# A change to a kernel

A Trainium2 kernel in raw Bass. Each change is traced through the code before it is run; then its result is given, and at the end why.

## The inputs

From the reference program:

~~~python
kernel_name = 'mk_flamingo_gated_d2_seqx_r8_9a874c'
~~~

The reference program's inputs, by name, type and shape:

~~~text
x: float32 [16, 64, 256]
ctx_512: float32 [16, 64, 64]
g_xattn: float32 [2]
g_ffn: float32 [2]
L0_ffn_wq_gate: int32 [704, 256]
L0_ffn_s_gate: float32 [704]
L0_ffn_wq_up: int32 [704, 256]
L0_ffn_s_up: float32 [704]
L0_ffn_wq_down: int32 [256, 704]
L0_ffn_s_down: float32 [256]
L1_xattn_Wc: float32 [256, 256]
L1_xattn_bc: float32 [256]
L1_ffn_gate_w: float32 [32, 256]
L1_ffn_w_gate_proj: float32 [32, 96, 256]
L1_ffn_w_up_proj: float32 [32, 96, 256]
L1_ffn_w_down_proj: float32 [32, 256, 96]
~~~

## The kernel

This version passes the check below. Parts that the changes do not touch are left out, as marked.

~~~python
from contextlib import ExitStack
import concourse.bass as bass
from concourse import mybir
ALU = mybir.AluOpType
ACT = mybir.ActivationFunctionType
AX = mybir.AxisListType
F32 = mybir.dt.float32
F32R = mybir.dt.float32r
I32 = mybir.dt.int32
P = 128
DM = 256
KC = DM // P
TT = 8
TOK = TT * P
HT = TT // 2
BATCH = 16
SEQ = 64
KEYS = 64
G = 4
# ... lines 20 to 39 left out
QT = TT // QP
# ... lines 41 to 50 left out
BACK = ((2, 3, 2, 3), (2, 3, 6, 0))
TWO = 12
X_TWO = 2
ALONE = 15
BESIDE = {0: (((0, 15),), ((0, 16),)), 1: (((0, 17),), ()), 2: (((0, 18),), ((0, 19),)), 3: (((0, 20),), ()),
          4: (((0, 21),), ()), 5: (((0, 22),), ()),
          6: (((0, 23),), ((0, 24),)), 7: (((0, 25),), ()), 8: (((0, 26),), ((0, 27),)), 9: (((0, 28),), ()),
          10: (((0, 29),), ()), 11: (((0, 30),), ()),
# ... lines 59 to 70 stand in the diff
    return next(p for p, (a, b) in enumerate(PASS) if a <= s < b)
def first(s):
    return s == PASS[pass_of(s)][0]
def last(s):
    return s + 1 == PASS[pass_of(s)][1]
def tokens(p):
    return slice(p * QTOK, (p + 1) * QTOK) if p < QP else slice((p - QP) * BLK, (p - QP + 1) * BLK)
def tiles(p):
# ... lines 79 to 87 left out
        self.eng, self.sem, self.n = eng, sem, 0
# ... lines 89 to 97 left out
class Attention:
    def __init__(self, layer, kv_heads, vbd, sb, sem):
        self.layer, self.hk = layer, kv_heads
        self.d = DM // G // kv_heads
        self.ns = kv_heads * KEYS
        self.npair = kv_heads // 2
        self.units = 4 if layer == 0 else 2
        self.total = self.units * TT
        self.scale = float(self.d) ** -0.5
        self.vbd = vbd
        n = f"a{layer}_"
        self.kmask = sb(n + "kmask", [P, kv_heads])
# ... lines 110 to 116 stand in the diff
        self.q_split = sem(n + "q_split")
        self.q_transposed = sem(n + "q_transposed")
        self.q_ready = sem(n + "q_ready")
        self.scored = sem(n + "scored")
        self.sub_done = sem(n + "sub_done")
        self.p_ready = sem(n + "p_ready")
        self.pt_done = sem(n + "pt_done")
        self.pts_ready = sem(n + "pts_ready")
        self.av_done = sem(n + "av_done")
        self.y_done = sem(n + "y_done")
        self.x_done = sem(n + "x_done")
        self.xb_ready = sem(n + "xb_ready")
        self.yt_done = sem(n + "yt_done")
# ... lines 130 to 135 stand in the diff
        self.xh_ready = sem(n + "xh_ready")
        self.xl_ready = sem(n + "xl_ready")
        self.chain = sem(n + "chain")
    def tile(self, n):
        return n // self.units
    def values_of(self, pair, b):
        at = (pair * BATCH + b) * VW
        return self.vbd[:, at:at + VW]
    def diagonal(self, half, start, step, n):
        size = BATCH * VW
# ... lines 146 to 172 left out
class Feed:
    def __init__(self, sem):
# ... lines 175 to 186 left out
        self.h_split = sem(n + "h_split")
# ... lines 188 to 206 left out
def build(nc, x_in, ctx_t, ctx_in, g_xattn, g_ffn, w0, s_gate, s_up, s_down, wc_t, bc, gate_t, w1, ident_in,
          kmask0, kmask1, sel_in, out):
    with ExitStack() as stack:
        def sb(name, shape, dt=F32):
            return stack.enter_context(nc.sbuf_tensor(name, shape, dt))
        def sem(name):
            return stack.enter_context(nc.semaphore(name))
        kbd = sb("kbd", [P, RING, 2, 2, 512], F32R)
        vbd0 = sb("vbd0", [P, 4 * BATCH * VW + VPAD])
        vbd1 = sb("vbd1", [P, 2 * BATCH * VW + VPAD])
        A = [Attention(0, 8, vbd0, sb, sem), Attention(1, 4, vbd1, sb, sem)]
        F = Feed(sem)
# ... lines 219 to 221 left out
        ctx_k = sb("ctx_k", [P, BATCH, KEYS])
        kh = sb("kh", [P, BATCH, KEYS], F32R)
        kl = sb("kl", [P, BATCH, KEYS])
        ctx_v = sb("ctx_v", [P, BATCH, 64])
        tg = sb("tg", [P, 4])
        sg = sb("sg", [P, F0])
        su = sb("su", [P, F0])
        sgh = sb("sgh", [P, F0])
        suh = sb("suh", [P, F0])
        sd = sb("sd", [P, KC])
        sdt = sb("sdt", [P, KC])
        wc = sb("wc", [P, KC, DM])
        bcb = sb("bcb", [P, DM])
        gw = sb("gw", [P, KC, EXPERTS])
        gwh = sb("gwh", [P, KC, EXPERTS], F32R)
        gwl = sb("gwl", [P, KC, EXPERTS], F32R)
        neghalf = sb("neghalf", [P, TT])
        one = sb("one", [P, 1])
        stats = sb("stats", [P, TT, 6])
# ... lines 241 to 251 stand in the diff
        qt = sb("qt", [P, 2, 2, G, SEQ], F32R)
        mx = sb("mx", [P, 2, 8])
        dt_ = sb("dt_", [P, 2, 512])
        pt = sb("pt", [P, 2, 512])
        pts = sb("pts", [P, 2, 4, P])
        rc = sb("rc", [P, 2, 16])
        yt = sb("yt", [P, 2, DM])
        yts = sb("yts", [P, KC, P])
        xh = sb("xh", [P, KC, TOK], F32R)
        xl = sb("xl", [P, KC, TOK], F32R)
        wraw = sb("wraw", [P, WRAW, WPACK])
        wrawi = wraw[:].bitcast(I32)
        wf = sb("wf", [P, 2, WPACK])
        wh = sb("wh", [P, SLOTS, WPACK], F32R)
        wl = sb("wl", [P, SLOTS, WPACK], F32R)
        s_t = sb("s_t", [P, 2, BLK])
        t_t = sb("t_t", [P, 2, BLK])
        h_t = sb("h_t", [P, 2, BLK])
# ... lines 270 to 276 stand in the diff
        top = sb("top", [P, HT, TOPK])
        esum = sb("esum", [P, HT])
        sel_raw = ot[0:2 * EXPERTS].rearrange("p k n -> p (k n)")
        sel = sb("sel", [2 * EXPERTS, QUADS * P], F32R)
        wts = sb("wts", [2 * EXPERTS, 2, BLK], F32R)
        bank = [stack.enter_context(nc.psum_tensor(f"bank{i}", [P, 512], F32)) for i in range(8)]
        x_loaded = [sem("x_loaded0"), sem("x_loaded1")]
        k_loaded = [sem("k_loaded0"), sem("k_loaded1")]
        m_loaded = sem("m_loaded")
        v_loaded = sem("v_loaded")
        i_loaded = sem("i_loaded")
        g_loaded = sem("g_loaded")
        w_const = sem("w_const")
        neg_ready = sem("neg_ready")
        tanh_ready = sem("tanh_ready")
        kh_ready = sem("kh_ready")
        kl_ready = sem("kl_ready")
        v_zeroed = [sem("v_zeroed0"), sem("v_zeroed1")]
# ... lines 295 to 300 stand in the diff
            b = slice(2 * t, 2 * t + 2)
            shape = [P, 2, a.hk, KEYS]
            part = kh[:].bitcast(F32) if r == 0 else kl[:]
            slot = (a.layer * TT + t) % RING
            return ops.tensor_tensor(kbd[:, slot, r, :, 0:a.ns].rearrange("p b (h t) -> p b h t", t=KEYS),
                                     part[:, b, :].unsqueeze(2).to_broadcast(shape),
                                     a.kmask[:].unsqueeze(1).unsqueeze(3).to_broadcast(shape), ALU.mult
                                     ).then_inc(ready, 1)
# ... lines 309 to 313 left out
        def _(sp):
# ... lines 315 to 318 left out
            for half in range(2):
                sp.dma_start(ctx_k[64 * half:64 * half + 64, 0:4], kt[:, 0:4]).then_inc(k_loaded[0], 16)
            sp.dma_start(A[0].kmask[:], kmask0).then_inc(m_loaded, 16)
            sp.dma_start(ident[:], ident_in).then_inc(i_loaded, 16)
            for half in range(2):
                sp.dma_start(ctx_k[64 * half:64 * half + 64, 4:BATCH], kt[:, 4:BATCH]).then_inc(k_loaded[1], 16)
            sp.dma_start(x[:, 2:TT, :], x_v[:, 2:TT, :]).then_inc(x_loaded[1], 16)
            for dst, src in ((tg[:, 0:2], g_xattn), (tg[:, 2:4], g_ffn)):
# ... lines 327 to 337 left out
            for dst, src in ((sg[:], s_gate), (su[:], s_up), (sd[:], s_down),
                             (wc[:], wc_t.rearrange("(k p) n -> p k n", p=P)),
                             (bcb[:], bc.rearrange("(a n) -> a n", a=1).to_broadcast([P, DM])),
                             (gw[:], gate_t.rearrange("(k p) n -> p k n", p=P)), (A[1].kmask[:], kmask1)):
                sp.dma_start(dst, src).then_inc(w_const, 16)
            sp.dma_start(sel_raw, sel_in).then_inc(R.sel_loaded, 16)
            def store(t0, t1):
                for t in range(t0, t1):
# ... lines 346 to 348 left out
                if i == LOADS - MC + 12:
                    store(0, HT)
                load(i)
            store(HT, TT)
            sp.wait_ge(stored, 16 * TT)
        @block.gpsimd
        def _(pool):
            ops = nc.gpsimd
# ... lines 357 to 366 stand in the diff
                if t:
                    pool.wait_ge(a.q_transposed, t)
                elif a.layer == 1:
                    pool.wait_ge(A[0].q_transposed, TT)
                ops.tensor_tensor(qs[:, :, 0, :], src, one[:].unsqueeze(2).to_broadcast([P, G, 64]), ALU.mult
                                  ).then_inc(a.qh_ready, 1)
                pool.wait_ge(a.qh_ready, t + 1)
                ops.tensor_tensor(qs[:, :, 1, :], src, qs[:, :, 0, :].bitcast(F32), ALU.subtract
                                  ).then_inc(a.q_split, 1)
            def key_part(a, t, r):
                if a.layer == 1 and t == 0 and r == 0:
                    pool.wait_ge(w_const, 16 * 7)
# ... lines 379 to 381 left out
                elif old >= 0:
                    pool.wait_ge(A[0].scored, A[0].units * (old + 1))
                keys(ops, a, t, r, a.k_ready)
            def w_low(i):
# ... lines 386 to 388 left out
                ops.tensor_tensor(wl[:, slot, :], src, wh[:, slot, :].bitcast(F32), ALU.subtract
                                  ).then_inc(F.w_split, 1)
            def tick0(n):
                a, (t, u) = A[0], divmod(n, 4)
                if u == 0 and t + 2 < TT:
                    key_part(a, t + 2, 0)
                if n == 3:
                    pool.wait_ge(kh_ready, 2)
                    ops.tensor_tensor(kl[:, 8:BATCH], ctx_k[:, 8:BATCH], kh[:, 8:BATCH].bitcast(F32), ALU.subtract
# ... lines 398 to 403 left out
                if u == 2 and 0 <= t - 1 < TT:
                    pool.wait_ge(a.y_done, 2 * t)
                    ops.tensor_tensor(x[:, t - 1, :], x[:, t - 1, :], yt[:, (t - 1) % 2, :], ALU.add).then_inc(a.x_done, 1)
                if u == 3 and 0 <= t - 1 < TT:
                    power2(a, t - 1)
                if u == 3 and t + 2 < TT:
                    q_split(a, t + 2)
# ... lines 411 to 422 stand in the diff
                    b = t0 + t - 2
                    if b >= 2:
                        pool.wait_ge(a.x_done, b - 1)
                    ops.tensor_tensor(xb[:, b % 2, :], x[:, b, :], bcb[:], ALU.add).then_inc(a.xb_ready, 1)
                if u == 1 and t < HT and t0 + t + 2 < TT:
                    for r in range(2):
                        key_part(a, t0 + t + 2, r)
            def tick(k, n):
                tick0(n) if k == 0 else tick1(k - 1, n)
            half = 4 * BATCH * VW // 2
            ops.memset(vbd0[:, half:], 0.0).then_inc(v_zeroed[0], 1)
            ops.memset(one[:], 1.0).then_inc(neg_ready, 1)
            ops.memset(neghalf[:], -0.5).then_inc(neg_ready, 1)
            pool.wait_ge(kh_ready, 1)
            ops.tensor_tensor(kl[:, 0:4], ctx_k[:, 0:4], kh[:, 0:4].bitcast(F32), ALU.subtract).then_inc(kl_ready, 1)
            pool.wait_ge(neg_ready, 2)
            power(A[0], 0, 2)
            q_split(A[0], 0)
            q_split(A[0], 1)
# ... lines 442 to 447 left out
            pool.wait_ge(kh_ready, 2)
            ops.tensor_tensor(kl[:, 4:8], ctx_k[:, 4:8], kh[:, 4:8].bitcast(F32), ALU.subtract).then_inc(kl_ready, 1)
            pool.wait_ge(kl_ready, 2)
            for n in range(ALONE + 1):
                tick0(n)
            for s in range(STEPS):
                if s in START:
                    tick1(START[s], 0)
                for k, n in beside(s, 0):
# ... lines 457 to 462 stand in the diff
                if s == 6:
                    ops.memset(vbd1[:], 0.0).then_inc(v_zeroed[1], 1)
                    pool.wait_ge(v_zeroed[1], 1)
                    value_ones(pool, ops, A[1])
                if s + 2 in START:
                    pool.wait_ge(bcb_ready, 1)
                    t = START[s + 2] * HT
                    power(A[1], t, t + 2)
                    q_split(A[1], t)
                if s + 1 in START:
                    t = START[s + 1] * HT
                    power(A[1], t + 2, t + 4)
                    q_split(A[1], t + 1)
        @block.scalar
        def _(act):
            def copy(dst, src, scale=1.0):
                return nc.scalar.activation(dst, src, ACT.Copy, scale=scale)
            def values(a):
                act.wait_ge(v_zeroed[a.layer], 2 - a.layer)
                for e in range(2):
                    half = slice(64 * e, 64 * e + 64)
                    copy(a.diagonal(half, e * a.d, 2 * a.d, a.d),
                         ctx_v[half].rearrange("p b (j r) -> p j b r", r=2 * a.d)[:, :, :, e * a.d:(e + 1) * a.d],
                         tg[half, 0:1] if a.layer == 0 else 1.0).then_inc(a.v_ready, 1)
            def q_copy(a, t):
                act.wait_ge(a.q_transposed, t + 1)
                if t >= 2:
                    act.wait_ge(a.scored, a.units * (t - 1))
                elif a.layer == 1:
# ... lines 492 to 497 stand in the diff
                    act.wait_ge(a.pt_done, n - 1)
                elif a.layer == 1:
                    act.wait_ge(A[0].pt_done, A[0].total)
                nc.scalar.activation(pt[:, n % 2, :], dt_[:, n % 2, :], ACT.Exp, scale=a.scale).then_inc(a.p_ready, 1)
            def pt_copy(a, n):
                act.wait_ge(a.pt_done, n + 1)
                if n >= 2:
                    act.wait_ge(a.av_done, n - 1)
                elif a.layer == 1:
                    act.wait_ge(A[0].av_done, A[0].total)
                for j in (0, 2):
                    copy(pts[:, n % 2, j:j + 2, :], bank[a.p_bank(n)][:, j * P:(j + 2) * P].rearrange(
                        "p (j c) -> p j c", c=P)).then_inc(a.pts_ready, 1)
            def yt_copy(t):
                a = A[1]
                act.wait_ge(a.yt_done, t + 1)
                if t:
                    act.wait_ge(a.proj_done, t)
                copy(yts[:], bank[a.m_bank(t)][:, 0:DM].rearrange("p (k c) -> p k c", c=P)).then_inc(a.yts_ready, 1)
            def x_high(a, t):
                act.wait_ge(a.xt_done, t + 1)
                if a.layer == 1:
                    act.wait_ge(F.u_done, PASS[t // QT][1])
                copy(xh[:, :, t * P:(t + 1) * P], bank[a.x_bank(t)][:, 0:DM].rearrange("p (k c) -> p k c", c=P)
                     ).then_inc(a.xh_ready, 1)
            def w_float(i):
# ... lines 524 to 526 left out
                nc.scalar.activation(wf[:, i % 2, :], wrawi[:, i % WRAW, :], ACT.Copy, bias=-ZERO_POINT
                                     ).then_inc(F.wf_ready, 1)
            def w_high(i):
# ... lines 530 to 536 left out
                copy(wh[:, slot, :], src).then_inc(F.wh_ready, 1)
            def tick0(n):
                a, (t, u) = A[0], divmod(n, 4)
                if u == 3 and t + 1 < TT:
                    q_copy(a, t + 1)
                if u == 2 and 0 <= t - 2 < TT:
                    x_high(a, t - 2)
                if 0 <= n - 1 < a.total:
                    pt_copy(a, n - 1)
                if n < a.total:
                    exp(a, n)
                if 2 <= n < 2 + 3 * F0 and (n - 2) % 3 == 0:
# ... lines 549 to 554 stand in the diff
                if n == 27:
                    values(A[1])
            def tick1(h, i):
# ... lines 558 to 571 stand in the diff
                c, w = s % F0, width(s)
                act.wait_ge(F.g_done, s + 1)
                if s >= 2:
                    act.wait_ge(F.sg_done, s - 1)
                nc.scalar.activation(s_t[:, s % 2, 0:w], bank[GB][:, 0:w], ACT.Tanh,
                                     scale=sgh[:, c:c + 1] if s < MOE0 else 0.5).then_inc(F.s_ready, 1)
            def round_h(s):
                w = width(s)
                if s < MOE0:
                    act.wait_ge(F.m_done, s + 1)
                else:
                    act.wait_ge(F.h_full, s - MOE0 + 1)
                if s >= 2:
                    act.wait_ge(F.dn_done, s - 1)
                copy(hh[:, s % 2, 0:w], h_t[:, s % 2, 0:w]).then_inc(F.hh_ready, 1)
            def take_out(p):
                act.wait_ge(F.dn_done, PASS[p][1])
                if p:
# ... lines 590 to 595 stand in the diff
                else:
                    copy(ot[:, 0, :], bank[DB[p][0]][:], tg[:, 3:4]).then_inc(F.ot_act, 1)
            def route_exp(h):
                act.wait_ge(R.d_ready, h + 1)
                nc.scalar.activation(ew[:], ew[:], ACT.Exp).then_inc(R.e_ready, 1)
            def route_high(h):
                act.wait_ge(R.wt_done, h + 1)
# ... lines 603 to 610 stand in the diff
            tick0(0)
# ... lines 612 to 620 stand in the diff
                    route_exp(ROUTED.index(s - 1))
                if s in START:
                    tick1(START[s], 0)
                for k, n in beside(s, 0):
                    tick(k, n + 1)
                m = s - MOE0 + PREP
                if 0 <= m < 2 * MC:
                    w_high(F0 + m)
                round_h(s)
                if s and first(s):
                    take_out(pass_of(s) - 1)
                for k, n in beside(s, 1):
# ... lines 633 to 639 stand in the diff
        def _(dve):
            ops = nc.vector
            chains = [Chain(dve, a.chain) for a in A]
            routing = Chain(dve, R.chain)
            def ln_stats(a, t0, t1):
                c = chains[a.layer]
                for t in range(t0, t1):
                    done = c.mark(ops.bn_stats(stats[:, t, :], x[:, t, :]))
                c.wait(done)
# ... lines 649 to 665 stand in the diff
                return chains[a.layer].mark(ops.reduce_max(mx[:, n % 2, :], s, AX.X))
            def shift(a, n, done):
                chains[a.layer].wait(done)
                if n >= 2:
                    dve.wait_ge(a.p_ready, n - 1)
                elif a.layer == 1:
                    dve.wait_ge(A[0].p_ready, A[0].total)
                ops.tensor_tensor(dt_[:, n % 2, :].rearrange("p (h t) -> p h t", t=KEYS),
                                  bank[a.s_bank(n)][:].rearrange("p (h t) -> p h t", t=KEYS),
                                  mx[:, n % 2, :].unsqueeze(2).to_broadcast([P, 8, KEYS]), ALU.subtract
                                  ).then_inc(a.sub_done, 1)
            def normalise(a, t, b2):
# ... lines 678 to 684 left out
                elif b2 == 0 and a.layer == 1:
                    dve.wait_ge(A[0].x_done, TT - 1 + t)
                for g2 in range(2):
                    pi, po = slice(64 * g2, 64 * g2 + 64), slice(64 * b2, 64 * b2 + 64)
                    done = ops.tensor_tensor(
                        yt[po, t % 2].rearrange("p (h i g d) -> p i h g d", h=a.hk, i=2, g=2)[:, :, :, g2, :],
                        o[pi, :, 0:64].rearrange("p i (h d) -> p i h d", d=a.d),
                        rs[pi].unsqueeze(3).to_broadcast([64, 2, a.hk, a.d]), ALU.mult)
                done.then_inc(a.y_done, 1)
            def residual(t):
                a = A[1]
                dve.wait_ge(a.xb_ready, t + 1)
                dve.wait_ge(a.proj_done, t + 1)
                ops.scalar_tensor_tensor(x[:, t, :], bank[a.m_bank(t)][:, 0:DM], tg[:, 1:2], xb[:, t % 2, :],
                                         ALU.mult, ALU.add).then_inc(a.x_done, 1)
            def next_stats(a, t):
                c = chains[a.layer]
# ... lines 702 to 716 stand in the diff
                ops.tensor_tensor(xl[:, :, tok], bank[a.x_bank(t)][:, 0:DM].rearrange("p (k c) -> p k c", c=P),
                                  xh[:, :, tok].bitcast(F32), ALU.subtract).then_inc(a.xl_ready, 1)
            def tick0(n):
                a, (t, u) = A[0], divmod(n, 4)
                if n < a.total:
                    done = maximum(a, n)
                if n < TWO:
# ... lines 724 to 731 stand in the diff
                    ln_stats(a, t + 2, t + 3)
                if u == 2 and 0 <= t - 1 < TT:
                    normalise(a, t - 1, 1)
                if u == 2 and 0 <= t - 2 < TT:
# ... lines 736 to 747 stand in the diff
                    ops.tensor_tensor(gwl[:], gw[:], gwh[:].bitcast(F32), ALU.subtract).then_inc(R.gw_split, 1)
            def tick1(h, i):
# ... lines 750 to 780 stand in the diff
                ops.scalar_tensor_tensor(t_t[:, k, 0:w], s_t[:, k, 0:w], 1.0, bank[GB][:, 0:w], ALU.add, ALU.mult
                                         ).then_inc(F.sg_done, 1)
            def multiply(s):
                k, w = s % 2, width(s)
                dve.wait_ge(F.u_done, s + 1)
# ... lines 786 to 791 stand in the diff
                    ops.tensor_tensor(t_t[:, k, :], bank[UB][:], t_t[:, k, :], ALU.mult).then_inc(F.m_done, 1)
            def weigh(s):
                k = s % 2
                dve.wait_ge(F.m_done, s + 1)
                dve.wait_ge(R.spread_done, (pass_of(s) - QP) * QUADS + quad(s) + 1)
                ops.tensor_tensor(h_t[:, k, :], bank[MASK][:], t_t[:, k, :], ALU.mult).then_inc(F.h_full, 1)
            def split_h(s):
                k, w = s % 2, width(s)
                dve.wait_ge(F.hh_ready, s + 1)
                ops.tensor_tensor(hl[:, k, 0:w], h_t[:, k, 0:w], hh[:, k, 0:w].bitcast(F32), ALU.subtract
                                  ).then_inc(F.h_split, 1)
            def take_out(p):
                dve.wait_ge(F.dn_done, PASS[p][1])
                dve.wait_ge(F.back_done, backs(p))
                ops.tensor_scalar(ot[:, 1, :], bank[DB[p][1]][:], tg[:, 3:4], None, ALU.mult).then_inc(F.ot_dve, 1)
            def add_quarter(p):
                t0, t1 = p * QT, (p + 1) * QT
                dve.wait_ge(F.back_done, t1)
                ops.tensor_tensor(x[:, t0:t1, :], bank[DB[p][0]][:].rearrange("p (t d) -> p t d", d=DM),
                                  x[:, t0:t1, :], ALU.add).then_inc(F.x_done, QT)
# ... lines 812 to 815 left out
            def route(h):
# ... lines 817 to 824 left out
                ops.tensor_tensor(ew[:], lg[:], top[:, :, 0:1].to_broadcast([P, HT, EXPERTS]), ALU.subtract
# ... lines 826 to 830 left out
            def route_norm(h):
                dve.wait_ge(R.e_ready, h + 1)
                routing.link(ops.tensor_tensor(ew[:], ew[:], rep[:], ALU.mult))
                routing.link(ops.reduce_sum(esum[:], ew[:], AX.X))
                routing.link(ops.reciprocal(esum[:], esum[:]))
                ops.scalar_tensor_tensor(ew[:], ew[:], 0.5, esum[:].unsqueeze(2).to_broadcast([P, HT, EXPERTS]),
                                         ALU.mult, ALU.mult).then_inc(R.w_ready, 1)
            def route_low(h):
                dve.wait_ge(R.wt_hi, h + 1)
                ops.tensor_tensor(wts[EXPERTS:2 * EXPERTS, h, :], bank[PB][0:EXPERTS, :],
                                  wts[0:EXPERTS, h, :].bitcast(F32), ALU.subtract).then_inc(R.wt_lo, 1)
            ops.memset(vbd0[:, 0:4 * BATCH * VW // 2], 0.0).then_inc(v_zeroed[0], 1)
            dve.wait_ge(x_loaded[0], 16)
            ln_stats(A[0], 0, 2)
# ... lines 845 to 854 stand in the diff
                if s:
                    split_h(s - 1)
                if s - 2 in ROUTED:
                    route_low(ROUTED.index(s - 2))
                if s in START:
                    tick1(START[s], 0)
                for k, n in beside(s, 0):
                    tick(k, n + 1)
# ... lines 863 to 868 left out
                if s - 1 in ROUTED:
                    route_norm(ROUTED.index(s - 1))
                for k, n in beside(s, 1):
                    tick(k, n + 1)
                if s == PASS[QP + 1][0]:
                    take_out(QP)
                if 0 <= s - PASS[QP + 1][0] - 1 < HT:
                    add_tile(QP, s - PASS[QP + 1][0] - 1)
# ... lines 877 to 886 stand in the diff
            take_out(QP + 1)
            for t in range(HT):
                add_tile(QP + 1, t)
        @block.tensor
        def _(pe):
            def q_transposes(a, t):
                pe.wait_ge(a.q_split, t + 1)
                if t:
# ... lines 895 to 901 left out
                for g in range(G):
# ... lines 903 to 905 left out
            def scores(a, n):
# ... lines 907 to 915 left out
                elif a.layer == 1:
# ... lines 917 to 925 left out
            def p_transposes(a, n):
# ... lines 927 to 929 left out
                elif a.layer == 1:
                    pe.wait_ge(A[0].pts_ready, 2 * A[0].total)
                if a.layer == 1 and n >= 2 * HT:
                    t, u = divmod(n, 2)
# ... lines 934 to 937 left out
                    if u == 1 and t - 2 >= HT:
                        pe.wait_ge(a.yts_ready, t - 1)
# ... lines 940 to 943 left out
            def values(a, n):
# ... lines 945 to 952 left out
                elif n == 0 and a.layer == 1:
# ... lines 954 to 961 left out
            def y_transposes(t):
                a = A[1]
                pe.wait_ge(a.y_done, 2 * (t + 1))
                if t % HT:
                    pe.wait_ge(a.x_done, t)
                pe.wait_ge(a.q_ready, (t // HT + 1) * HT)
                if t >= HT:
                    pe.wait_ge(a.pts_ready, 2 * min(2 * t + 5, a.total))
                for k in range(KC):
                    done = nc.tensor.transpose(bank[a.m_bank(t)][:, k * P:(k + 1) * P], yt[:, t % 2, k * P:(k + 1) * P],
                                               ident[:])
                done.then_inc(a.yt_done, 1)
            def project(t):
                a = A[1]
                pe.wait_ge(a.yts_ready, t + 1)
                if t >= HT:
                    pe.wait_ge(a.pts_ready, 2 * min(2 * t + 6, a.total))
                for k in range(KC):
                    done = nc.tensor.matmul(bank[a.m_bank(t)][:, 0:DM], yts[:, k, :], wc[:, k, :], start=(k == 0),
                                            stop=(k == KC - 1))
                done.then_inc(a.proj_done, 1)
            def x_transposes(a, t):
                pe.wait_ge(a.xm_ready, t + 1)
                if t:
                    pe.wait_ge(a.xl_ready, t)
                if a.layer == 0 and t >= X_TWO:
                    pe.wait_ge(a.q_ready, min(t + 3, TT))
                if a.layer == 1 and t == 0:
                    pe.wait_ge(A[0].xl_ready, TT)
                if a.layer == 1 and t >= HT:
                    pe.wait_ge(a.sub_done, a.total)
                for k in range(KC):
                    done = nc.tensor.transpose(bank[a.x_bank(t)][:, k * P:(k + 1) * P], xm[:, k * P:(k + 1) * P],
                                               ident[:])
                done.then_inc(a.xt_done, 1)
            def logits(t):
                a = A[1]
                pe.wait_ge(a.xl_ready, t + 1)
                end = (t // HT + 1) * HT
                pe.wait_ge(a.yts_ready, min(t + 3, end))
                pe.wait_ge(a.x_done, min(t + 2, end))
                if t >= HT:
                    pe.wait_ge(a.pts_ready, 2 * a.total)
                if t == 0:
                    pe.wait_ge(R.gw_split, 2)
                col = 3 * P + t % HT * EXPERTS
                tok = slice(t * P, (t + 1) * P)
                for k in range(KC):
                    for i, (xs, ws) in enumerate(((xh, gwh), (xh, gwl), (xl, gwh))):
                        done = nc.tensor.matmul(bank[a.m_bank(t)][:, col:col + EXPERTS], xs[:, k, tok], ws[:, k, :],
                                                start=(k == 0 and i == 0), stop=(k == KC - 1 and i == 2))
                if t % HT == HT - 1:
                    done.then_inc(R.logits_done, 1)
            def tick0(n):
                a, (t, u) = A[0], divmod(n, 4)
                if u == 2 and t + 1 < TT:
                    q_transposes(a, t + 1)
                if u == 1 and 0 <= t - 2 < TT:
                    x_transposes(a, t - 2)
                if n + 1 < a.total:
                    scores(a, n + 1)
                if 0 <= n - 2 < a.total:
                    values(a, n - 2)
                if n < a.total:
                    p_transposes(a, n)
            def tick1(h, i):
# ... lines 1028 to 1049 stand in the diff
                nc.tensor.matmul(o, wh[:, slot, w_sl], rh, start=first, stop=False, skip_group_check=reopened)
                nc.tensor.matmul(o, wh[:, slot, w_sl], rl, start=False, stop=False, skip_group_check=reopened)
                return nc.tensor.matmul(o, wl[:, slot, w_sl], rh, start=False, stop=stop, skip_group_check=reopened)
            def slot_of(s):
                return (s % F0 if s < MOE0 else s - MOE0) % SLOTS
            def gate(s):
                p = pass_of(s)
                if s < F0:
                    pe.wait_ge(F.w_split, s + 1)
                elif s >= MOE0:
# ... lines 1060 to 1081 left out
            def down(s):
                p, k, w = pass_of(s), s % 2, width(s)
                pe.wait_ge(F.h_split, s + 1)
# ... lines 1085 to 1134 left out
            for s in range(STEPS):
                gate(s)
                if s in START:
                    scores(A[1], START[s] * 2 * HT)
# ... lines 1139 to 1149 left out
                if s + 1 in START:
                    q_transposes(A[1], START[s + 1] * HT)
# ... lines 1152 to 1156 left out
def kernel(x, ctx_512, g_xattn, g_ffn, L0_ffn_wq_gate, L0_ffn_s_gate, L0_ffn_wq_up, L0_ffn_s_up, L0_ffn_wq_down,
# ... lines 1158 to 1163 left out
    A = np.asarray
# ... lines 1165 to 1180 left out
    ins = {
        "x_in": A(x).reshape(TOK, DM),
        "ctx_t": ctx.transpose(2, 0, 1).reshape(64, BATCH * KEYS),
# ... lines 1184 to 1208 left out
    return r.results[0]["out"].reshape(BATCH, SEQ, DM)
~~~

## The check

Each version is built for the chip and then run in the instruction-level simulator with its race detector on. The run must end, and the outputs must be finite and agree with the reference within bounds. A version can fail by a data race, a semaphore race, a deadlock, NaN or inf, wrong values, a read of memory that it has not written, or a refusal by the build. The simulator fills memory that was never written with NaN and refuses most reads of bytes that still belong to an earlier tile.

## Change 1, to the kernel above

~~~diff
--- before.py
+++ after.py
@@ -59,12 +59,17 @@
           12: (((0, 31),), ((0, 32),)), 13: (((0, 33),), ((0, 34),)), 14: (((1, 0),), ((0, 35),)),
           15: (((1, 1),), ((1, 2), (0, 36))), 16: (((1, 3),), ((1, 4), (0, 37))),
           17: (((1, 5),), ((1, 6), (0, 38))), 18: (((1, 7),), ((1, 8),)), 19: (((1, 9),), ((1, 10),)),
-          20: (((1, 11),), ((1, 12),)), 21: (((1, 13),), ((1, 14),)), 22: (((1, 15),), ((1, 16),))}
+          20: (((1, 11),), ()), 21: (((1, 12),), ()), 22: (((1, 13),), ((1, 14),))}
 BESIDE.update({s: ((), ((2, s - 28),)) for s in range(28, 45)})
 START = {14: 0, 27: 1}
 ROUTED = (22, 44)
 BACK_AT = {7: 0, 13: 1, 19: 2, 25: 3}
 PREP = 3
+LAG = {"y": (4, 5), "project": (5, 6), "residual": (6, 7), "apply": (7, 8), "turn": (7, 9), "split": (8, 10),
+       "logits": (8, 10)}
+def due(stage, h, i):
+    t, odd = divmod(i - LAG[stage][h], 2)
+    return [] if odd or not 0 <= t < HT else [h * HT + t]
 def beside(s, place):
     return BESIDE[s][place] if s in BESIDE else ()
 def pass_of(s):
@@ -110,7 +115,10 @@
         self.k_ready = sem(n + "k_ready")
         self.v_ready = sem(n + "v_ready")
         self.ones_ready = sem(n + "ones_ready")
+        self.mean_ready = sem(n + "mean_ready")
+        self.mean2_ready = sem(n + "mean2_ready")
         self.var_ready = sem(n + "var_ready")
+        self.pow_ready = sem(n + "pow_ready")
         self.rstd_ready = sem(n + "rstd_ready")
         self.xn_ready = sem(n + "xn_ready")
         self.qh_ready = sem(n + "qh_ready")
@@ -130,6 +138,7 @@
         self.yts_ready = sem(n + "yts_ready")
         self.proj_done = sem(n + "proj_done")
         self.var2_ready = sem(n + "var2_ready")
+        self.pow2_ready = sem(n + "pow2_ready")
         self.rstd2_ready = sem(n + "rstd2_ready")
         self.xm_ready = sem(n + "xm_ready")
         self.xt_done = sem(n + "xt_done")
@@ -241,11 +250,15 @@
         mv = sb("mv", [P, TT, 2])
         ve = sb("ve", [P, TT])
         rstd = sb("rstd", [P, TT])
+        nmean = sb("nmean", [P, TT])
+        nmr = sb("nmr", [P, TT])
         xn = sb("xn", [P, DM])
         stats2 = sb("stats2", [P, 6])
         mv2 = sb("mv2", [P, 2])
         ve2 = sb("ve2", [P, 1])
         rstd2 = sb("rstd2", [P, 1])
+        nmean2 = sb("nmean2", [P, 1])
+        nmr2 = sb("nmr2", [P, 1])
         xm = sb("xm", [P, DM])
         xb = sb("xb", [P, 2, DM])
         qs = sb("qs", [P, G, 2, 64], F32R)
@@ -270,7 +283,6 @@
         hh = sb("hh", [P, 2, BLK], F32R)
         hl = sb("hl", [P, 2, BLK], F32R)
         ot = sb("ot", [P, KC, BLK])
-        idle = sb("idle", [P, 1])
         lg = sb("lg", [P, HT, EXPERTS])
         rep = sb("rep", [P, HT, EXPERTS])
         ew = sb("ew", [P, HT, EXPERTS])
@@ -295,6 +307,8 @@
         k0_ready = sem("k0_ready")
         bcb_ready = sem("bcb_ready")
         scales_ready = sem("scales_ready")
+        suh_ready = sem("suh_ready")
+        sdt_ready = sem("sdt_ready")
         stored = sem("stored")
         block = stack.enter_context(nc.Block())
         def keys(ops, a, t, r, ready):
@@ -357,10 +371,17 @@
             def power(a, t0, t1):
                 pool.wait_ge(a.var_ready, t1)
                 ops.tensor_tensor(rstd[:, t0:t1], ve[:, t0:t1], neghalf[:, 0:t1 - t0], ALU.pow
+                                  ).then_inc(a.pow_ready, t1 - t0)
+                pool.wait_ge(a.pow_ready, t1)
+                pool.wait_ge(a.mean_ready, t1)
+                ops.tensor_tensor(nmr[:, t0:t1], nmean[:, t0:t1], rstd[:, t0:t1], ALU.mult
                                   ).then_inc(a.rstd_ready, t1 - t0)
             def power2(a, t):
                 pool.wait_ge(a.var2_ready, t + 1)
-                ops.tensor_tensor(rstd2[:], ve2[:], neghalf[:, 0:1], ALU.pow).then_inc(a.rstd2_ready, 1)
+                ops.tensor_tensor(rstd2[:], ve2[:], neghalf[:, 0:1], ALU.pow).then_inc(a.pow2_ready, 1)
+                pool.wait_ge(a.pow2_ready, t + 1)
+                pool.wait_ge(a.mean2_ready, t + 1)
+                ops.tensor_tensor(nmr2[:], nmean2[:], rstd2[:], ALU.mult).then_inc(a.rstd2_ready, 1)
             def q_split(a, t):
                 src = xn[:].rearrange("p (g d) -> p g d", g=G)
                 pool.wait_ge(a.xn_ready, t + 1)
@@ -411,12 +432,15 @@
                 if t == TT - 1 and u in (1, 3):
                     for r in range(2):
                         key_part(A[1], u // 2, r)
+                if n == 12:
+                    pool.wait_ge(scales_ready, 1)
+                    ops.tensor_tensor(suh[:], sgh[:], su[:], ALU.mult).then_inc(suh_ready, 1)
                 if n >= 4 and (n - 4) % 3 == 0 and (n - 4) // 3 < F0:
                     w_low((n - 4) // 3)
             def tick1(h, i):
                 a, (t, u), t0 = A[1], divmod(i, 2), h * HT
-                if u == 1 and 0 <= t - 3 < HT:
-                    power2(a, t0 + t - 3)
+                for b in due("residual", h, i):
+                    power2(a, b)
                 if u == 0 and t + 2 < HT:
                     q_split(a, t0 + t + 2)
                 if u == 0 and 0 <= t - 2 < HT:
@@ -457,6 +481,7 @@
                     tick(k, n + 1)
                 m = s - MOE0 + PREP - 1
                 if 0 <= m < 2 * MC:
+                    pool.wait_ge(F.h_split, s)
                     w_low(F0 + m)
                 for k, n in beside(s, 1):
                     tick(k, n + 1)
@@ -492,6 +517,29 @@
                     act.wait_ge(A[0].scored, A[0].total)
                 copy(qt[:, t % 2], bank[a.m_bank(t)][:].rearrange("p (g b s) -> p b g s", b=2, s=SEQ)
                      ).then_inc(a.q_ready, 1)
+            def layer_norm(a, t):
+                act.wait_ge(a.rstd_ready, t + 1)
+                if t:
+                    act.wait_ge(a.q_split, t)
+                elif a.layer == 1:
+                    act.wait_ge(A[0].q_split, TT)
+                nc.scalar.activation(xn[:].rearrange("p (g h d) -> p h g d", g=G, d=a.d),
+                                     x[:, t, :].rearrange("p (h g d) -> p h g d", g=G, d=a.d), ACT.Identity,
+                                     bias=nmr[:, t:t + 1], scale=rstd[:, t:t + 1]).then_inc(a.xn_ready, 1)
+            def next_apply(a, t):
+                act.wait_ge(a.rstd2_ready, t + 1)
+                if t:
+                    act.wait_ge(a.xt_done, t)
+                elif a.layer == 1:
+                    act.wait_ge(A[0].xt_done, TT)
+                nc.scalar.activation(xm[:], x[:, t, :], ACT.Identity, bias=nmr2[:], scale=rstd2[:]
+                                     ).then_inc(a.xm_ready, 1)
+            def scales():
+                act.wait_ge(w_const, 16 * 7)
+                act.wait_ge(tanh_ready, 1)
+                copy(sgh[:], sg[:], 0.5).then_inc(scales_ready, 1)
+                copy(sdt[:], sd[:], tg[:, 2:3]).then_inc(sdt_ready, 1)
+                copy(bcb[:], bcb[:], tg[:, 1:2]).then_inc(bcb_ready, 1)
             def exp(a, n):
                 act.wait_ge(a.sub_done, n + 1)
                 if n >= 2:
@@ -549,6 +597,12 @@
                     w_float((n - 2) // 3)
                 if 3 <= n < 3 + 3 * F0 and (n - 3) % 3 == 0:
                     w_high((n - 3) // 3)
+                if u == 0 and 0 <= t - 2 < TT:
+                    next_apply(a, t - 2)
+                if u == 3 and t + 2 < TT:
+                    layer_norm(a, t + 2)
+                if n == 10:
+                    scales()
                 if n == 12:
                     act.wait_ge(R.sel_loaded, 16)
                     copy(sel[:], sel_raw).then_inc(R.sel_ready, 1)
@@ -558,14 +612,18 @@
                 a, (t, u), t0, n = A[1], divmod(i, 2), h * HT, h * HT * 2 + i
                 if u == 1 and t + 1 < HT:
                     q_copy(a, t0 + t + 1)
-                if u == 0 and 0 <= t - 3 < HT:
-                    yt_copy(t0 + t - 3)
-                if u == 0 and 0 <= t - 5 < HT:
-                    x_high(a, t0 + t - 5)
+                for b in due("project", h, i):
+                    yt_copy(b)
+                for b in due("split", h, i):
+                    x_high(a, b)
                 if 0 <= i - 1 < 2 * HT:
                     pt_copy(a, n - 1)
                 if i < 2 * HT:
                     exp(a, n)
+                for b in due("apply", h, i):
+                    next_apply(a, b)
+                if u == 0 and t + 2 < HT:
+                    layer_norm(a, t0 + t + 2)
             def tick(k, n):
                 tick0(n) if k == 0 else tick1(k - 1, n)
             def gate(s):
@@ -590,6 +648,7 @@
                     act.wait_ge(F.back_done, backs(p))
                 if p < QP:
                     act.wait_ge(R.sel_ready, 1)
+                    act.wait_ge(sdt_ready, 1)
                     for h in range(KC):
                         copy(ot[:, h, 0:QTOK], bank[DB[p][h]][:, h * QTOK:(h + 1) * QTOK], sdt[:, h:h + 1]
                              ).then_inc(F.ot_act, 1)
@@ -603,8 +662,8 @@
                 copy(wts[0:EXPERTS, h, :], bank[PB][0:EXPERTS, :]).then_inc(R.wt_hi, 1)
             act.wait_ge(k_loaded[0], 32)
             copy(kh[:, 0:4], ctx_k[:, 0:4]).then_inc(kh_ready, 1)
-            act.wait_ge(k_loaded[1], 32)
-            copy(kh[:, 4:BATCH], ctx_k[:, 4:BATCH]).then_inc(kh_ready, 1)
+            layer_norm(A[0], 0)
+            layer_norm(A[0], 1)
             q_copy(A[0], 0)
             act.wait_ge(g_loaded, 32)
             nc.scalar.activation(tg[:], tg[:], ACT.Tanh).then_inc(tanh_ready, 1)
@@ -612,9 +671,11 @@
             act.wait_ge(tanh_ready, 1)
             act.wait_ge(v_loaded, 32)
             values(A[0])
+            act.wait_ge(k_loaded[1], 32)
+            copy(kh[:, 4:BATCH], ctx_k[:, 4:BATCH]).then_inc(kh_ready, 1)
             for n in range(1, ALONE + 1):
                 tick0(n)
-            act.wait_ge(scales_ready, 4)
+            act.wait_ge(scales_ready, 1)
             for s in range(STEPS):
                 gate(s)
                 if s - 1 in ROUTED:
@@ -633,7 +694,10 @@
                     tick(k, n + 1)
                 if s - 1 in ROUTED:
                     route_high(ROUTED.index(s - 1))
+                if s + 2 in START:
+                    layer_norm(A[1], START[s + 2] * HT)
                 if s + 1 in START:
+                    layer_norm(A[1], START[s + 1] * HT + 1)
                     q_copy(A[1], START[s + 1] * HT)
             take_out(2 + QP - 1)
         @block.vector
@@ -649,17 +713,10 @@
                 for t in range(t0, t1):
                     done = c.mark(ops.bn_aggr(mv[:, t, :], stats[:, t, :]))
                 c.wait(done)
+                ops.tensor_scalar(nmean[:, t0:t1].unsqueeze(2), mv[:, t0:t1, 0:1], -1.0, None, ALU.mult
+                                  ).then_inc(a.mean_ready, t1 - t0)
                 ops.tensor_scalar(ve[:, t0:t1].unsqueeze(2), mv[:, t0:t1, 1:2], EPS, None, ALU.add
                                   ).then_inc(a.var_ready, t1 - t0)
-            def layer_norm(a, t):
-                dve.wait_ge(a.rstd_ready, t + 1)
-                if t:
-                    dve.wait_ge(a.q_split, t)
-                elif a.layer == 1:
-                    dve.wait_ge(A[0].q_split, TT)
-                ops.tensor_scalar(xn[:].rearrange("p (g h d) -> p h g d", g=G, d=a.d),
-                                  x[:, t, :].rearrange("p (h g d) -> p h g d", g=G, d=a.d),
-                                  mv[:, t, 0:1], rstd[:, t:t + 1], ALU.subtract, ALU.mult).then_inc(a.xn_ready, 1)
             def maximum(a, n):
                 dve.wait_ge(a.scored, n + 1)
                 s = bank[a.s_bank(n)][:].rearrange("p (h t) -> p h t", t=KEYS)
@@ -702,15 +759,8 @@
                 dve.wait_ge(a.x_done, t + 1)
                 c.link(ops.bn_stats(stats2[:], x[:, t, :]))
                 c.link(ops.bn_aggr(mv2[:], stats2[:]))
+                ops.tensor_scalar(nmean2[:], mv2[:, 0:1], -1.0, None, ALU.mult).then_inc(a.mean2_ready, 1)
                 ops.tensor_scalar(ve2[:], mv2[:, 1:2], EPS, None, ALU.add).then_inc(a.var2_ready, 1)
-            def next_apply(a, t):
-                dve.wait_ge(a.rstd2_ready, t + 1)
-                if t:
-                    dve.wait_ge(a.xt_done, t)
-                elif a.layer == 1:
-                    dve.wait_ge(A[0].xt_done, TT)
-                ops.tensor_scalar(xm[:], x[:, t, :], mv2[:, 0:1], rstd2[:], ALU.subtract, ALU.mult
-                                  ).then_inc(a.xm_ready, 1)
             def x_low(a, t):
                 dve.wait_ge(a.xh_ready, t + 1)
                 tok = slice(t * P, (t + 1) * P)
@@ -724,8 +774,6 @@
                     shift(a, n, done)
                 if u == 0 and 0 <= t - 1 < TT:
                     normalise(a, t - 1, 0)
-                if u == 0 and 0 <= t - 2 < TT:
-                    next_apply(a, t - 2)
                 if u == 1 and t + 2 < TT:
                     if t == 0:
                         dve.wait_ge(x_loaded[1], 16)
@@ -736,12 +784,8 @@
                     x_low(a, t - 2)
                 if u == 3 and 0 <= t - 1 < TT:
                     next_stats(a, t - 1)
-                if u == 3 and t + 2 < TT:
-                    layer_norm(a, t + 2)
                 if TWO <= n < a.total:
                     shift(a, n, done)
-                if n == 10:
-                    scales()
                 if n == 26:
                     ops.tensor_copy(gwh[:], gw[:]).then_inc(R.gw_split, 1)
                     dve.wait_ge(R.gw_split, 1)
@@ -750,31 +794,18 @@
                 a, (t, u), t0, n = A[1], divmod(i, 2), h * HT, h * HT * 2 + i
                 if i < 2 * HT:
                     done = maximum(a, n)
-                if u == 1 and 0 <= t - 3 < HT:
-                    residual(t0 + t - 3)
+                for b in due("residual", h, i):
+                    residual(b)
                 if 0 <= i - 3 < 2 * HT:
                     normalise(a, (n - 3) // 2, (n - 3) % 2)
-                if u == 1 and 0 <= t - 3 < HT:
-                    next_stats(a, t0 + t - 3)
-                if u == 0 and 0 <= t - 4 < HT:
-                    next_apply(a, t0 + t - 4)
-                if u == 0 and 0 <= t - 5 < HT:
-                    x_low(a, t0 + t - 5)
+                for b in due("residual", h, i):
+                    next_stats(a, b)
+                for b in due("split", h, i):
+                    x_low(a, b)
                 if i < 2 * HT:
                     shift(a, n, done)
-                if u == 0 and t + 2 < HT:
-                    layer_norm(a, t0 + t + 2)
             def tick(k, n):
                 tick0(n) if k == 0 else tick1(k - 1, n)
-            def scales():
-                dve.wait_ge(w_const, 16 * 7)
-                dve.wait_ge(tanh_ready, 1)
-                ops.tensor_scalar(sgh[:], sg[:], 0.5, None, ALU.mult).then_inc(scales_ready, 1)
-                ops.scalar_tensor_tensor(suh[:], sg[:], 0.5, su[:], ALU.mult, ALU.mult).then_inc(scales_ready, 1)
-                ops.tensor_scalar(sdt[:], sd[:], tg[:, 2:3], None, ALU.mult).then_inc(scales_ready, 1)
-                ops.tensor_scalar(bcb[:], bcb[:], tg[:, 1:2], None, ALU.mult).then_inc(bcb_ready, 1)
-                dve.wait_ge(scales_ready, 3)
-                ops.tensor_copy(idle[:], one[:]).then_inc(scales_ready, 1)
             def gate(s):
                 k, w = s % 2, width(s)
                 dve.wait_ge(F.s_ready, s + 1)
@@ -786,6 +817,7 @@
                 dve.wait_ge(F.sg_done, s + 1)
                 if s < MOE0:
                     c = s % F0
+                    dve.wait_ge(suh_ready, 1)
                     ops.scalar_tensor_tensor(h_t[:, k, 0:w], bank[UB][:, 0:w], suh[:, c:c + 1], t_t[:, k, 0:w],
                                              ALU.mult, ALU.mult).then_inc(F.m_done, 1)
                 else:
@@ -845,10 +877,8 @@
             dve.wait_ge(m_loaded, 16)
             dve.wait_ge(kh_ready, 1)
             keys(ops, A[0], 0, 0, k0_ready)
-            layer_norm(A[0], 0)
             dve.wait_ge(kl_ready, 1)
             keys(ops, A[0], 0, 1, k0_ready)
-            layer_norm(A[0], 1)
             for n in range(ALONE + 1):
                 tick0(n)
             for s in range(STEPS):
@@ -877,10 +907,6 @@
                 if s in BACK_AT:
                     dve.wait_ge(F.x_done, backs(BACK_AT[s] + 1))
                     ln_stats(A[1], backs(BACK_AT[s]), backs(BACK_AT[s] + 1))
-                if s + 2 in START:
-                    layer_norm(A[1], START[s + 2] * HT)
-                if s + 1 in START:
-                    layer_norm(A[1], START[s + 1] * HT + 1)
                 if s in ROUTED:
                     route(ROUTED.index(s))
             split_h(STEPS - 1)
@@ -1028,22 +1054,24 @@
                 a, (t, u), t0, n = A[1], divmod(i, 2), h * HT, h * HT * 2 + i
                 if u == 0 and t + 1 < HT:
                     q_transposes(a, t0 + t + 1)
-                if u == 0 and 0 <= t - 5 < HT:
-                    logits(t0 + t - 5)
-                if u == 0 and 0 <= t - 3 < HT:
-                    project(t0 + t - 3)
-                if h == 1 and u == 1 and 0 <= t - 2 < HT:
-                    y_transposes(t0 + t - 2)
-                if u == 1 and 0 <= t - 4 < HT:
-                    x_transposes(a, t0 + t - 4)
+                for b in due("logits", h, i):
+                    logits(b)
+                for b in due("project", h, i):
+                    project(b)
+                if h == 1:
+                    for b in due("y", h, i):
+                        y_transposes(b)
+                for b in due("turn", h, i):
+                    x_transposes(a, b)
                 if i + 1 < 2 * HT:
                     scores(a, n + 1)
                 if 0 <= i - 2 < 2 * HT:
                     values(a, n - 2)
                 if i < 2 * HT:
                     p_transposes(a, n)
-                if h == 0 and u == 1 and 0 <= t - 2 < HT:
-                    y_transposes(t0 + t - 2)
+                if h == 0:
+                    for b in due("y", h, i):
+                        y_transposes(b)
             def tick(k, n):
                 tick0(n) if k == 0 else tick1(k - 1, n)
             def product(o, w_sl, slot, rh, rl, first, stop, reopened=False):
~~~

### Trace

1. The diff, in its order.
- `BESIDE` 20 to 22 thin the layer-1 ticks. `LAG` and `due` replace the fixed offsets of the layer-1 stages.
- New semaphores `mean_ready`, `mean2_ready`, `pow_ready`, `pow2_ready`, `suh_ready`, `sdt_ready`; new SBUF `nmean`, `nmr` [P,8] and `nmean2`, `nmr2` [P,1]; `idle` removed.
- Pool: `power` and `power2` gain a multiply into `nmr`/`nmr2`; `suh` is made at n == 12; `w_low` gains a wait on `F.h_split`.
- ScalarE: takes `layer_norm` (`xn`), `next_apply` (`xm`) and `scales` (`sgh`, `sdt`, `bcb`); the second `kh` copy moves after `values(A[0])`; `tick1` uses `due`.
- VectorE: loses those blocks, gains two negated means and a `suh_ready` wait; `tick1` uses `due`.
- TensorE: `tick1` uses `due` for `logits`, `project`, `y_transposes`, `x_transposes`.

2. Arithmetic of the moved norm. ScalarE computes `func(scale * in + bias)`. With scale = rstd and bias = -mean·rstd this equals (x - mean)·rstd. `nmr` is written after `pool.wait_ge(a.pow_ready, t1)` and `mean_ready`, and read after `rstd_ready`. The Trainium skill allows per-partition pointer operands for scale and bias, so the operands are legal.

3. Start-up. Can ScalarE block in `layer_norm(A[0], 0)`? It needs `rstd_ready` 1. Pool reaches `power(A[0], 0, 2)` after `kh_ready` 1, which ScalarE has already issued, and after VectorE's `ln_stats`. `layer_norm(A[0], 1)` needs `q_split` 1, issued by Pool after `xn_ready` 1. No cycle. The later `kh` copy feeds `kh_ready` 2, for which Pool waits before its tick 0; tick 0 of ScalarE needs `sub_done` 1, whose first keys come from `kh[:, 0:4]`. Some Pool lines there are left out, but the printed ones close without a loop.

4. Scales. `sgh` is written before `scales_ready` 1; Pool reads it after that wait, and `su` has landed because ScalarE first waited `w_const` 112. VectorE waits `suh_ready`, ScalarE waits `sdt_ready`. Closed.

5. Layer-0 reuse of `rstd2` and `nmr2`. Pool's `power2(t)` may overwrite them only after ScalarE's `next_apply(t-1)`. `power2(t)` waits on `next_stats(t)` at u == 3. VectorE ran `x_low(t-1)` at u == 2 before it, which waits on `xh_ready`, then `xt_done`, then `xm_ready` of t-1. Ordered.

6. Layer-1 schedule on TensorE, h = 0, from `LAG` and `due`:
- y: `i - 4 = 2t`, so tiles 0,1,2,3 at i = 4,6,8,10
- project: i = 5,7,9,11
- turn: i = 7,9,11,13
- logits: i = 8,10,12,14

Early stages: `y_transposes(0)` at i = 4 waits `y_done` 2, which comes from VectorE's `normalise(0, 1)` at its i = 4. It also waits `q_ready` 4, from ScalarE's `q_copy(3)` at i = 5, which needs `q_transposes(3)`, placed at the head of TensorE's i = 4. `project(0)` at i = 5 waits `yts_ready` 1 from `yt_copy(0)`. These advance, as far as the printed lines go.

7. The i = 8 tick of TensorE, h = 0, in code order. `due("logits", 0, 8)`: `divmod(0, 2)` gives tile 0, so `logits(0)` comes first. `due("project", 0, 8)` is odd, so empty. The turn list is empty. `i + 1 < 8` is false; `values(a, 6)` runs; `p_transposes` does not. At the end, `due("y", 0, 8)`: `divmod(4, 2)` gives tile 2, so `y_transposes(2)` is last.

What does `logits(0)` wait for? Its body is untouched by the diff: `end = 4`, then `pe.wait_ge(a.yts_ready, min(t + 3, end))`, which is `yts_ready >= 3`.

8. Who raises `yts_ready` to 3? The only increment is in `yt_copy`, one per call. `yt_copy(0)` and `yt_copy(1)` follow the project lag, at ScalarE's i = 5 and 7, giving 2. The third is `yt_copy(2)` at ScalarE's i = 9. It opens with `act.wait_ge(a.yt_done, t + 1)`, so `yt_done >= 3`. The only increment of `yt_done` is `done.then_inc(a.yt_done, 1)` in `y_transposes`, and the third comes from `y_transposes(2)`. By step 7 that call stands after `logits(0)` in the same TensorE tick.

So TensorE waits at `logits(0)` for `yts_ready` 3; ScalarE waits for `yt_done` 3; the instruction that would give it stands behind TensorE's wait. Semaphore waits hold the instruction stream, and TensorE's pull-ahead window moves only LDWEIGHTS, so the transposes cannot overtake.

9. Could a different mapping of `BESIDE` to TensorE ticks undo this? Some TensorE loop lines are left out. Both calls are inside one `tick1(0, 8)`, so their order does not depend on where that tick is placed. Before the change, `logits` ran at `t - 5`, i = 10 for tile 0, while `y_transposes(2)` ran at u == 1 with t - 2 = 2, i = 9. The third transpose was then already issued, so the constant 3 agreed with the passing code. The new gap of logits minus y is 4 ticks, exactly two tiles, and the y call is last in the tick.

10. Half h = 1: logits for tile b at i = 2b + 10, y for b + 2 at i = 2b + 9. The wait there is satisfiable, so the cycle belongs to h = 0 only.

11. Remaining place: layer-1 reuse of `rstd2`/`nmr2`, h = 0. VectorE's `next_stats(b+1)` at i = 2b + 8 precedes `x_low(b)` in the same tick. For b = 0 and 1, `normalise` at i = 8 and 10 plausibly follows `values(5)` and `values(7)`, which stand after the x transposes on TensorE (its wait is left out). For b = 2, i = 12 has no `normalise`; `residual(3)` waits on `project(3)`, which precedes `x_transposes(2)` at i = 11. No printed wait then orders Pool's `power2(3)` write after ScalarE's `next_apply(2)` read. A race is possible there, but only at i = 12, past the stop at i = 8.

12. Weighing. The cycle of steps 7 and 8 holds on every schedule and is met first: `logits(0)` needs the third `yt_copy`, which needs `y_transposes(2)` queued behind it. The possible race of step 11 lies beyond it. The forecast is a deadlock in the first half of layer 1.

Verdict before the run: it deadlocks (chance of passing: 3 in 100).

### Result

The version deadlocked.

~~~text
DeadlockException: Deadlock detected!
simulate(): machine quiescent with 7 timeline(s) still parked — deadlock:
  Core 0: PE waits for ACT, ACT waits for PE.
  Core 0: PE is stuck at I-4504 (EventSemaphore, just before kernel.py:1037): a1_yts_ready (Sem156) is 2 and must be >= 3. ACT I-1258 (Activation, kernel.py:504) would add 1, but comes 1 instruction after I-1257, where ACT is stuck; 5 more instructions would add to it.
  Core 0: ACT is stuck at I-1257 (EventSemaphore, just before kernel.py:504): a1_yt_done (Sem155) is 2 and must be >= 3. PE I-4522 (Matmult, kernel.py:997) would add 1, but comes 14 instructions after I-4504, where PE is stuck; 5 more instructions would add to it.
  Core 0: SP is stuck at I-88 (DMACopy, kernel.py:349): f_w_split (Sem171) is 6 and must be >= 7. PL I-473 (TensorTensor, kernel.py:410) would add 1, but comes 8 instructions after I-460, where PL is stuck; 47 more instructions would add to it.
  Core 0: PL is stuck at I-460 (TensorTensor, kernel.py:381): a1_var2_ready (Sem158) is 2 and must be >= 3. DVE I-2540 (TensorScalarPtr, kernel.py:763) would add 1, but comes 13 instructions after I-2519, where DVE is stuck; 5 more instructions would add to it.
  Core 0: DVE is stuck at I-2519 (Reciprocal, kernel.py:739): a1_av_done (Sem151) is 6 and must be >= 7. PE I-4517 (Matmult, kernel.py:985) would add 1, but comes 11 instructions after I-4504, where PE is stuck; 9 more instructions would add to it.
~~~

## Trying a fix

Steps 7 and 8 found it: PE's `a1_yts_ready` 2 against 3 is `logits(0)`; ACT's `a1_yt_done` 2 against 3 is `yt_copy(2)`. For `h == 0` the wait must count only transposes already issued, `t + 2`. Step 11's unordered reuse of `nmean2`, `ve2`, `rstd2`, `nmr2` needs `xm_ready`.

~~~diff
--- before.py
+++ after.py
@@ -758,4 +758,6 @@
                 c = chains[a.layer]
                 dve.wait_ge(a.x_done, t + 1)
+                if t:
+                    dve.wait_ge(a.xm_ready, t)
                 c.link(ops.bn_stats(stats2[:], x[:, t, :]))
                 c.link(ops.bn_aggr(mv2[:], stats2[:]))
@@ -1025,5 +1027,5 @@
                 pe.wait_ge(a.xl_ready, t + 1)
                 end = (t // HT + 1) * HT
-                pe.wait_ge(a.yts_ready, min(t + 3, end))
+                pe.wait_ge(a.yts_ready, min(t + (2 if t < HT else 3), end))
                 pe.wait_ge(a.x_done, min(t + 2, end))
                 if t >= HT:
~~~

`project(t + 1)` already waits for `yts_ready` `t + 2`, so the new count is reachable and covers every copy of transposes issued before `logits(t)`. `next_apply(t - 1)` stands one tick before `next_stats(t)`, so `xm_ready` closes no cycle and orders both Pool's and ScalarE's reads before the overwrites. The left-out bank waits, written for the old lags, likely carry the remaining risk: a race on `x_bank` or a missed handoff. A pass is likelier than not. Chance of passing: 74 in 100.

The patched version passed the check.

The run confirms that the cycle is gone; it was not on a chip, and neither hunk ran alone, so the race is unproven. The patch cures, but the `xm_ready` wait before `bn_stats` gives up overlap: of what `next_stats` writes, only `nmean2` and `ve2` need order after Pool's reads. Step 11 names only "`rstd2`/`nmr2`". "One tick before" is three in layer 0. At t = 3, `project(3)` gives the count. The bank-wait risk guessed at left-out lines.

## Why change 1 failed

The change breaks this rule: a wait must not need an increment that depends on an instruction behind it in its own stream. Before the change `y_transposes(2)` at i = 9 stood ahead of `logits(0)` at i = 10. A chip would hang too, since the Trainium skill's TensorE page lets only LDWEIGHTS be pulled ahead.

The trace in hindsight. The forecast of a deadlock was right. Steps 7 and 8 decided it, and step 9 correctly names why the old offsets were safe.

Step 3 closes partly over left-out Pool lines, and step 11 partly over a left-out wait in `normalise`. The run reached layer 1, which settles step 3's start-up doubt.

Step 11's race was never shown by a run. The patched version orders it with `dve.wait_ge(a.xm_ready, t)` in `next_stats`: Pool's `power2(t)` follows through `var2_ready`. The step looked only at h = 0 and at the read by `next_apply`. It left out h = 1, where `next_stats(b + 1)` comes at 2b + 9 and `x_low(b)` at 2b + 10, and the reuse of `nmean2` and `ve2`, which Pool reads and VectorE overwrites; the same wait orders that too, because `next_apply` runs after `rstd2_ready`.

To carry over. When pipeline stages are rescheduled on an in-order engine, recompute every look-ahead wait constant in the unchanged stage bodies, per half, and check that every link of the producer chain that lies in the waiting engine's own stream stands before the wait. When a block moves to another engine, name again what orders each reuse of its single buffers.
